# Rescheduling of the second column pair on the Vector engine: cross-attention evacuation, second LayerNorm, weight conversion and the first FFN units, with the matching ScalarE order

A Trainium2 kernel in raw Bass, reviewed for correctness before it was run.

## The reference

~~~python
import numpy as np
import jax
import jax.numpy as jnp
def _softmax(x, axis=-1):
    return jax.nn.softmax(x, axis=axis)
def _gelu(x):
    return jax.nn.gelu(x, approximate=True)
def _silu(x):
    return jax.nn.silu(x)
def _sigmoid(x):
    return jax.nn.sigmoid(x)
def _layernorm(x, axis=-1, eps=1e-05):
    m = jnp.mean(x, axis=axis, keepdims=True)
    v = jnp.var(x, axis=axis, keepdims=True)
    return (x - m) / jnp.sqrt(v + eps)
def _scatter_add(tgt, idx, src, axis=0):
    return tgt.at[idx].add(src)
def _segment_sum(src, seg, n):
    return jax.ops.segment_sum(src, seg, n)
kernel_name = 'mk_flamingo_gated_d1_seqx_r2_639a69'
def setup_inputs(seed: int=0):
    np.random.seed(seed)
    _w = jnp.asarray
    def _rec_inputs():
        import jax
        import jax.numpy as jnp
        _rk = jax.random.key(seed)
        x = -0.000125 + 0.9999 * jax.random.normal(jax.random.fold_in(_rk, 1), (2, 1024, 2048), jnp.float32)
        _lenS = 1024 - jax.random.randint(jax.random.fold_in(_rk, 7), (2,), 0, max(1, 1024 // 4) + 1, jnp.int32)
        _lenS2 = 2048 - jax.random.randint(jax.random.fold_in(_rk, 8), (2,), 0, max(1, 2048 // 4) + 1, jnp.int32)
        _ctx_4096P = jax.random.normal(jax.random.fold_in(_rk, 11), (2, 16, 2048), jnp.float32)
        _ctx_4096c = jax.random.dirichlet(jax.random.fold_in(_rk, 511), 0.3 * jnp.ones((16,), jnp.float32), (2, 2048))
        _ctx_4096t = jnp.einsum('bsk,bkd->bsd', _ctx_4096c, _ctx_4096P)
        _ctx_4096t = _ctx_4096t * jax.lax.rsqrt(jnp.mean(jnp.square(_ctx_4096t)) + 1e-12) * 0.953939
        ctx_4096 = -5.72187e-05 + 0.999849 * (_ctx_4096t + 0.3 * jax.random.normal(jax.random.fold_in(_rk, 611), (2, 2048, 2048), jnp.float32))
        _g = jax.random.normal(jax.random.fold_in(_rk, 9001), (2, 1), jnp.float32)
        _g = jnp.sign(_g) * jnp.maximum(jnp.abs(_g), 1.0) + (_g == 0) * 1.0
        g_xattn = _g[0]
        g_ffn = _g[1]
        return (x, ctx_4096, g_xattn, g_ffn)
    x, ctx_4096, g_xattn, g_ffn = _rec_inputs()
    def _L0_xattn_setup():
        import jax, jax.numpy as jnp
        import numpy as np
        QMIN = 0.0
        QMAX = 255.0
        def fake_quant(x, scale, zp):
            s = scale.reshape(())
            z = zp.reshape(())
            q = jnp.clip(jnp.round(x / s + z), QMIN, QMAX)
            return (q - z) * s
        key = jax.random.key(seed)
        k1, k2 = jax.random.split(key)
        B, M, K, N = (4, 1024, 2048, 2048)
        x1 = jax.random.normal(k1, (B, M, K), dtype=jnp.float32)
        x2 = jax.random.normal(k2, (B, K, N), dtype=jnp.float32)
        x1_scale = jnp.full((1,), 8.0 / 255.0, dtype=jnp.float32)
        x1_zp = jnp.full((1,), 128.0, dtype=jnp.float32)
        x2_scale = jnp.full((1,), 8.0 / 255.0, dtype=jnp.float32)
        x2_zp = jnp.full((1,), 128.0, dtype=jnp.float32)
        return {'x1': x1, 'x2': x2, 'x1_scale': x1_scale, 'x1_zp': x1_zp, 'x2_scale': x2_scale, 'x2_zp': x2_zp}
    _L0_xattn_all = _L0_xattn_setup()
    _L0_xattn_in = {k: v for k, v in _L0_xattn_all.items() if k in ('x1_scale', 'x1_zp', 'x2_scale', 'x2_zp')}
    del _L0_xattn_all
    def _L0_ffn_setup():
        import jax, jax.numpy as jnp
        import numpy as np
        EPS = 1e-05
        QN, QP = (-128.0, 127.0)
        key = jax.random.key(seed)
        kx, kw = jax.random.split(key)
        x = jax.random.normal(kx, (4, 1024, 2048), dtype=jnp.float32)
        weight = jax.random.normal(kw, (2048, 2048), dtype=jnp.float32)
        return {'x': x, 'weight': weight}
    _L0_ffn_all = _L0_ffn_setup()
    _L0_ffn_in = {k: v for k, v in _L0_ffn_all.items() if k in ('weight',)}
    del _L0_ffn_all
    return {'x': x, 'ctx_4096': ctx_4096, 'g_xattn': g_xattn, 'g_ffn': g_ffn, 'L0_xattn_x1_scale': _L0_xattn_in['x1_scale'], 'L0_xattn_x1_zp': _L0_xattn_in['x1_zp'], 'L0_xattn_x2_scale': _L0_xattn_in['x2_scale'], 'L0_xattn_x2_zp': _L0_xattn_in['x2_zp'], 'L0_ffn_weight': _L0_ffn_in['weight']}
def reference(x, ctx_4096, g_xattn, g_ffn, L0_xattn_x1_scale, L0_xattn_x1_zp, L0_xattn_x2_scale, L0_xattn_x2_zp, L0_ffn_weight):
    import jax
    import jax.numpy as jnp
    def _L0_xattn_ref(x1, x2, x1_scale, x1_zp, x2_scale, x2_zp):
        import jax, jax.numpy as jnp
        import numpy as np
        QMIN = 0.0
        QMAX = 255.0
        def fake_quant(x, scale, zp):
            s = scale.reshape(())
            z = zp.reshape(())
            q = jnp.clip(jnp.round(x / s + z), QMIN, QMAX)
            return (q - z) * s
        q1 = fake_quant(x1, x1_scale, x1_zp)
        q2 = fake_quant(x2, x2_scale, x2_zp)
        return jnp.matmul(q1, q2)
    def _L0_ffn_ref(x, weight):
        import jax, jax.numpy as jnp
        import numpy as np
        EPS = 1e-05
        QN, QP = (-128.0, 127.0)
        s = QP / jnp.clip(jnp.max(jnp.abs(x), axis=-1, keepdims=True), 1e-05, None)
        q = jnp.clip(jnp.round(x * s), QN, QP)
        xq = q / s
        scale_w = 1.0 / jnp.clip(jnp.mean(jnp.abs(weight)), EPS, None)
        tw = jnp.clip(jnp.round(weight * scale_w), -1.0, 1.0)
        out = jnp.einsum('bsi,oi->bso', xq, tw) / scale_w
        return out
    x = x + jnp.tanh(g_xattn[0]) * _L0_xattn_ref(_layernorm(x, axis=-1), ctx_4096, L0_xattn_x1_scale, L0_xattn_x1_zp, L0_xattn_x2_scale, L0_xattn_x2_zp)
    x = x + jnp.tanh(g_ffn[0]) * _L0_ffn_ref(_layernorm(x, axis=-1), L0_ffn_weight)
    return x
_drawn_inputs = setup_inputs
def setup_inputs(seed=0):
    import zlib
    import numpy as np
    out = dict(_drawn_inputs(seed))
    spreads = {}
    factors = {}
    for name, (base, spread) in spreads.items():
        noise = np.random.default_rng([zlib.crc32(name.encode()), seed]).standard_normal(out[name].shape)
        drawn = base * np.exp(spread * noise) if base else spread * noise
        out[name] = jnp.asarray(drawn.astype(out[name].dtype))
    for name, factor in factors.items():
        out[name] = (out[name] * factor).astype(out[name].dtype)
    return out
~~~

## The kernel before

This version passed the check below.

~~~python
import concourse.bass as bass
from concourse import mybir
from contextlib import ExitStack
def flamingo_gated_block(nc, x, ctx, g_xattn, g_ffn, s1, z1, s2, z2, weight, out):
    f32, bf16 = mybir.dt.float32, mybir.dt.bfloat16
    i8, i16, i32 = mybir.dt.int8, mybir.dt.int16, mybir.dt.int32
    ALU, ACT, AX = mybir.AluOpType, mybir.ActivationFunctionType, mybir.AxisListType
    P = 128
    B, S, D = x.shape
    M = S // P
    K = D // P
    NC = 512
    C = D // NC
    U = C * M
    KP = 2
    PIECES = K // KP
    PW = KP * NC
    NB = 4
    WT = D // P
    TP = 3
    HELD = WT // 2
    TPC = NC // P
    EPS, FLOOR, QP = 1e-5, 1e-5, 127.0
    assert K == WT and M == 2 * NB and K * P == D and ctx.shape == (B, D, D)
    def unit(b, ffn, c, m):
        return (2 * b + ffn) * U + (c // 2) * 2 * M + (m // NB) * 2 * NB + (c % 2) * NB + m % NB
    UPPER = C * PIECES
    AGAIN = UPPER + 2 * HELD
    LATER = AGAIN + 2 * HELD
    def ctx_item(piece):
        return piece if piece < UPPER else LATER + piece - UPPER
    def turn_ln1(b, m):
        return m if b == 0 else 4 * M + m
    def turn_ln2(b, m):
        return (M + m if m < NB else 2 * M + m) if b == 0 else 5 * M + m
    def turn_w(t):
        return M + NB + t if t < HELD else 2 * M + t
    def times(n):
        return sum(1 for i in range(n % TP, n + 1, TP) if not turn_w(HELD) <= i <= turn_w(WT - 1))
    def turned(n):
        return 16 * (n // 2 + 1)
    def again_item(t, half):
        return AGAIN + 2 * (t - HELD) + half
    LN1_OPS, LN2_OPS, PEAK_OPS = 8, 7, 6
    x_t = x.rearrange("b (m p) d -> (b m) p d", p=P)
    out_t = out.rearrange("b (m p) d -> (b m) p d", p=P)
    ctx_t = ctx.rearrange("b (g p i) n -> b g p i n", p=P, i=KP)
    w_t = weight.rearrange("(t p) i -> t p i", p=P)
    es = ExitStack()
    with es:
        def sb(name, shape, dt):
            return es.enter_context(nc.sbuf_tensor(name, shape, dt))
        def sem(name):
            return es.enter_context(nc.semaphore(name))
        h = sb("h", [P, M, D], f32)
        lhs = sb("lhs", [P, M, K, P], bf16)
        q2 = sb("q2", [P, 2, K, NC], bf16)
        tw = sb("tw", [P, C, K, NC], bf16)
        w_held = tw[:, :, :, :].rearrange("p c k n -> p (c k n)").bitcast(f32)
        ring = sb("ring", [P, NB, PW], f32)
        ctx_i8 = sb("ctx_i8", [P, NB, PW], i8)
        tile_i8 = sb("tile_i8", [P, TP, D], i8)
        turned_i8 = sb("turned_i8", [P, 2, D // 2], i16)
        smalls = sb("smalls", [P, 360], f32)
        taken = [0]
        def small(*shape):
            n = shape[0] * (shape[1] if len(shape) > 1 else 1)
            taken[0] += n
            ap = smalls[:, taken[0] - n:taken[0]]
            return ap.rearrange("p (a n) -> p a n", n=shape[1]) if len(shape) > 1 else ap
        raw = small(6)
        th = small(2)
        dz = small(2)
        inv_s = small(2)
        two_inv = small(1)
        gain1 = small(1)
        gate2 = small(1)
        minus_dz = small(2)
        rest = small(2, 2)
        parts = small(3).bitcast(bf16).rearrange("p (i z) -> p i z", z=2)
        odd = small(2)
        odd_sum = small(1)
        odd_zero = small(1).bitcast(i32)
        stats = small(M, 6 * C)
        a1, b1 = small(M), small(M)
        a2, b2 = small(M), small(M)
        half_amax = small(M)
        gain2 = small(M)
        mv, ve, sd, rs, tsd = ([small(2 if i == 0 else 1) for _ in range(2)] for i in range(5))
        hr1 = small(1)
        hr2, nb2 = small(M), small(M)
        amax = small(2)
        inv_amax = small(1)
        w_part = small(2 * HELD + HELD)
        w_sum = small(1)
        w_all = small(1)
        w_mean = small(1)
        w_scale = small(1)
        gate_w = small(1)
        acc = [es.enter_context(nc.psum_tensor(f"acc{i}", [P, NC], f32)) for i in range(NB)]
        spare = es.enter_context(nc.psum_tensor("spare", [P, D], f32))
        gates_in = sem("gates_in")
        quant_in = sem("quant_in")
        x0_in = [sem(f"x0_in{c}") for c in range(C)]
        x_in = [sem(f"x_in{j}") for j in range(NB)]
        ring_in = [sem(f"ring_in{j}") for j in range(NB)]
        held_in = [sem(f"held_in{t}") for t in range(HELD)]
        ring_used = [sem(f"ring_used{j}") for j in range(NB)]
        consts = sem("consts")
        zero_parts = sem("zero_parts")
        tanh_done = sem("tanh_done")
        ctx_ready = sem("ctx_ready")
        ln1 = sem("ln1")
        ln2 = sem("ln2")
        sqrt1 = sem("sqrt1")
        sqrt2 = sem("sqrt2")
        peak = sem("peak")
        half_ln = sem("half_ln")
        i8_ready = [sem(f"i8_ready{j}") for j in range(TP)]
        turn_done = [sem(f"turn_done{j}") for j in range(2)]
        lhs_x = sem("lhs_x")
        lhs_h = sem("lhs_h")
        tw_ready = sem("tw_ready")
        held_abs = sem("held_abs")
        w_steps = sem("w_steps")
        w_all_done = sem("w_all_done")
        acc_done = sem("acc_done")
        acc_free = sem("acc_free")
        gain2_done = sem("gain2_done")
        stored = [sem(f"stored{j}") for j in range(NB)]
        block = es.enter_context(nc.Block())
        def flat(ap):
            return ap.rearrange("p a n -> p (a n)")
        def converted(n):
            for b in range(B):
                for m in range(M):
                    if n == turn_ln1(b, m):
                        return lhs_x, b * M + m + 1
                    if n == turn_ln2(b, m):
                        return lhs_h, b * M + m + 1
            return tw_ready, next(t for t in range(WT) if n == turn_w(t)) + 1
        def pairs_apart(n):
            return turned_i8[:, n % 2, :].bitcast(i8).rearrange("p (g q i) -> p g i q", q=P, i=2)
        def landed(eng, i):
            eng.wait_ge(ring_in[i % NB], 16 * (i // NB + 1))
        def turn(eng, n):
            if n in (turn_ln2(0, 0), turn_ln1(1, 0), turn_ln2(1, 0)):
                eng.wait_ge(turn_done[(n - 1) % 2], turned(n - 1))
            if turn_w(HELD) <= n <= turn_w(WT - 1):
                for half in range(2):
                    i = again_item(n - turn_w(0) - NB, half)
                    eng.wait_ge(ring_used[i % NB], i // NB + 1)
            else:
                eng.wait_ge(i8_ready[n % TP], times(n))
            if n >= 2:
                eng.wait_ge(*converted(n - 2))
            eng.dma_start_transpose(turned_i8[:, n % 2, :].rearrange("p (g q) -> p g q", q=P),
                                    tile_i8[:, n % TP, :].bitcast(i16)).then_inc(turn_done[n % 2], 16)
        @block.sync
        def _(sp):
            loads = []
            def pace(landing, value, size):
                behind = 0
                for earlier, reached, its_size in reversed(loads):
                    if behind >= 2:
                        sp.wait_ge(earlier, reached)
                        break
                    behind += its_size
                loads.append((landing, value, size))
            def load_x(b, m):
                pace(x_in[m % NB], 32 * (2 * b + m // NB + (m % NB > 0)), 2)
                if m > NB:
                    sp.wait_ge(x_in[m % NB], 32 * (2 * b + 1))
                for cols in (slice(0, PW), slice(PW, D)):
                    sp.dma_start(h[:, m, cols], x_t[b * M + m][:, cols]).then_inc(x_in[m % NB], 16)
            def load_item(i, src):
                pace(ring_in[i % NB], 16 * (i // NB + 1), 1)
                if i >= NB:
                    sp.wait_ge(ring_used[i % NB], i // NB)
                place = ring[:, i % NB, :]
                sp.dma_start(place if len(src.shape) == 2 else place.rearrange("p (k n) -> p k n", k=KP),
                             src).then_inc(ring_in[i % NB], 16)
            def load_ctx(piece):
                b, c, p = piece // (C * PIECES), piece // PIECES % C, piece % PIECES
                load_item(ctx_item(piece), ctx_t[b, p, :, :, c * NC:(c + 1) * NC])
            def load_upper(first, n):
                load_item(first + n, w_t[HELD + n // 2][:, n % 2 * PW:(n % 2 + 1) * PW])
            def load_held(t):
                pace(held_in[t], 32, 2)
                for s in range(0, D, PW):
                    sp.dma_start(w_held[:, t * D + s:t * D + s + PW], w_t[t][:, s:s + PW]).then_inc(held_in[t], 16)
            def store(b, pair, m):
                cols = slice(pair * 2 * NC, (pair + 1) * 2 * NC)
                sp.wait_ge(acc_free, NB + 1 + unit(b, 1, 2 * pair + 1, m))
                sp.dma_start(out_t[b * M + m][:, cols], h[:, m, cols]).then_inc(stored[m % NB], 16)
            for c in range(C):
                sp.dma_start(h[:, 0, c * NC:(c + 1) * NC], x_t[0][:, c * NC:(c + 1) * NC]).then_inc(x0_in[c], 16)
            for n, v in enumerate((g_xattn, g_ffn)):
                sp.dma_start(raw[:, n:n + 1], v.rearrange("(a n) -> a n", a=1).to_broadcast([P, 1])).then_inc(gates_in, 16)
            def load_pieces(first, end):
                for piece in range(first, end):
                    load_ctx(piece)
            load_pieces(0, 2)
            load_x(0, 1)
            load_pieces(2, 4)
            load_x(0, 2)
            load_pieces(4, 7)
            load_x(0, 3)
            load_pieces(7, 12)
            load_x(0, 4)
            load_pieces(12, 16)
            for m in range(NB + 1, M):
                load_x(0, m)
            load_pieces(16, 20)
            for t in range(HELD):
                load_held(t)
            load_pieces(20, 32)
            for n in range(2 * HELD):
                load_upper(UPPER, n)
            for m in range(2):
                turn(sp, turn_ln2(0, m))
            for n in range(NB):
                load_upper(AGAIN, n)
            for m in range(2, NB):
                turn(sp, turn_ln2(0, m))
            for t in range(HELD):
                turn(sp, turn_w(t))
            for m in range(NB, M):
                turn(sp, turn_ln2(0, m))
            for t in range(HELD, WT):
                if t + 2 < WT:
                    for half in range(2):
                        load_upper(AGAIN, 2 * (t + 2 - HELD) + half)
                turn(sp, turn_w(t))
                if t % 2:
                    store(0, 0, t // 2 - NB)
            load_pieces(UPPER, UPPER + 2 * PIECES)
            for j in range(NB):
                store(0, 0, NB + j)
            for half in range(2):
                for j in range(NB + 1):
                    m = half * NB + j
                    if j < NB:
                        store(0, 1, m)
                    if j:
                        sp.wait_ge(stored[j - 1], 16 * (3 + half))
                        load_x(1, m - 1)
            load_pieces(UPPER + 2 * PIECES, UPPER + 4 * PIECES)
            for m in range(M):
                turn(sp, turn_ln2(1, m))
            with sp.Fori(0, 2) as pair:
                with sp.Fori(0, 2) as half:
                    for j in range(NB):
                        sp.wait_ge(acc_free, pair * (2 * M) + half * (2 * NB) + (NB + 1 + unit(1, 1, 1, j)))
                        cols = bass.ds(pair * (2 * NC), 2 * NC)
                        sp.dma_start(out_t[bass.ds(half * NB + (M + j), 1), :, cols].rearrange("o p d -> p (o d)"),
                                     flat(h[:, bass.ds(half * NB + j, 1), cols])).then_inc(stored[j], 16)
            for j in range(NB):
                sp.wait_ge(stored[j], 16 * B * 4)
        @block.gpsimd
        def _(pool):
            def quant(n, tile, scale, offset):
                if n >= TP:
                    pool.wait_ge(turn_done[(n - TP) % 2], turned(n - TP))
                nc.gpsimd.tensor_scalar(tile_i8[:, n % TP, :], tile, scale, offset,
                                        ALU.mult, ALU.add).then_inc(i8_ready[n % TP], 1)
            def quant1(b, m):
                pool.wait_ge(ln1, (b * M + m + 1) * LN1_OPS)
                quant(turn_ln1(b, m), h[:, m, :], a1[:, m:m + 1], b1[:, m:m + 1])
            def quant2(b, m):
                pool.wait_ge(peak, (b * M + m + 1) * PEAK_OPS)
                quant(turn_ln2(b, m), h[:, m, :], a2[:, m:m + 1], b2[:, m:m + 1])
            def ctx_quant(piece):
                i = ctx_item(piece)
                landed(pool, i)
                pool.wait_ge(ctx_ready, piece - (NB - 1))
                nc.gpsimd.tensor_scalar(ctx_i8[:, piece % NB, :], ring[:, i % NB, :], inv_s[:, 1:2], dz[:, 1:2],
                                        ALU.mult, ALU.add).then_inc(ring_used[i % NB], 1)
            def held_quant(t):
                quant(turn_w(t), w_held[:, t * D:(t + 1) * D], w_scale[:, 0:1], 0.0)
            def again_quant(t):
                n = turn_w(t)
                pool.wait_ge(turn_done[(n - TP) % 2], turned(n - TP))
                for half in range(2):
                    i = again_item(t, half)
                    landed(pool, i)
                    nc.gpsimd.tensor_scalar(tile_i8[:, n % TP, half * PW:(half + 1) * PW], ring[:, i % NB, :],
                                            w_scale[:, 0:1], 0.0, ALU.mult, ALU.add).then_inc(ring_used[i % NB], 1)
            def step(count, ins):
                count[0] += 1
                ins.then_inc(zero_parts, 1)
                pool.wait_ge(zero_parts, count[0])
            pool.wait_ge(consts, 1)
            G, n = nc.gpsimd, [0]
            step(n, G.tensor_scalar(minus_dz[:, :], dz[:, :], -1.0, 0.0, ALU.mult, ALU.add))
            step(n, G.tensor_copy(parts[:, 0, :], minus_dz[:, :]))
            step(n, G.tensor_tensor(rest[:, 0, :], minus_dz[:, :], parts[:, 0, :], ALU.subtract))
            step(n, G.tensor_copy(parts[:, 1, :], rest[:, 0, :]))
            step(n, G.tensor_tensor(rest[:, 1, :], rest[:, 0, :], parts[:, 1, :], ALU.subtract))
            step(n, G.tensor_copy(parts[:, 2, :], rest[:, 1, :]))
            step(n, G.tensor_tensor(odd[:, :], dz[:, :], dz[:, :], ALU.mult))
            step(n, G.tensor_tensor(odd_sum[:, :], odd[:, 0:1], odd[:, 1:2], ALU.add))
            step(n, G.tensor_scalar(odd_zero[:, :], odd_sum[:, :], 0.0, None, ALU.is_gt))
            for m in range(NB):
                quant1(0, m)
            for piece in range(PIECES, 2 * PIECES):
                ctx_quant(piece)
            for m in range(NB, M):
                quant1(0, m)
            for piece in range(2 * PIECES, 4 * PIECES):
                ctx_quant(piece)
            for m in range(NB - 1):
                quant2(0, m)
            pool.wait_ge(w_steps, 1)
            nc.gpsimd.partition_all_reduce(w_all[:, :], w_sum[:, :], P, bass.bass_isa.ReduceOp.add).then_inc(w_all_done, 1)
            quant2(0, NB - 1)
            pool.wait_ge(w_steps, 3)
            for t in range(1, HELD, 2):
                held_quant(t)
            for m in range(NB, M):
                quant2(0, m)
            for t in range(HELD + 1, WT, 2):
                again_quant(t)
            for piece in range(4 * PIECES, 6 * PIECES):
                ctx_quant(piece)
            for m in range(M):
                quant1(1, m)
            for piece in range(6 * PIECES, 8 * PIECES):
                ctx_quant(piece)
            for m in range(M):
                quant2(1, m)
        @block.scalar
        def _(act):
            for n, v in enumerate((z1, z2, s1, s2)):
                act.dma_start(raw[:, 2 + n:3 + n], v.rearrange("(a n) -> a n", a=1).to_broadcast([P, 1])).then_inc(quant_in, 16)
            act.wait_ge(gates_in, 2 * 16)
            nc.scalar.activation(th[:, :], raw[:, 0:2], ACT.Tanh).then_inc(tanh_done, 1)
            def ctx_quant(piece):
                i = ctx_item(piece)
                landed(act, i)
                if piece >= NB:
                    act.wait_ge(ctx_ready, piece - (NB - 1))
                nc.scalar.activation(ctx_i8[:, piece % NB, :], ring[:, i % NB, :], ACT.Identity,
                                     bias=dz[:, 1:2], scale=inv_s[:, 1:2]).then_inc(ring_used[i % NB], 1)
            def ctx_bf(piece):
                i, chunk, p = ctx_item(piece), piece // PIECES, piece % PIECES
                act.wait_ge(ring_used[i % NB], i // NB + 1)
                if chunk >= 2:
                    act.wait_ge(acc_done, unit((chunk - 2) // C, 0, (chunk - 2) % C, M - 1) + 1)
                nc.scalar.activation(flat(q2[:, chunk % 2, p * KP:(p + 1) * KP, :]), ctx_i8[:, piece % NB, :],
                                     ACT.Copy).then_inc(ctx_ready, 1)
            def ctx_pieces(first, end):
                ctx_quant(first)
                for piece in range(first, end):
                    if piece + 1 < end:
                        ctx_quant(piece + 1)
                    ctx_bf(piece)
            def ctx_chunk(chunk):
                for p in range(PIECES):
                    ctx_bf(chunk * PIECES + p)
            def deviation1(b, m):
                act.wait_ge(ln1, (b * M + m) * LN1_OPS + 3)
                nc.scalar.activation(sd[0][:, :], ve[0][:, :], ACT.Sqrt).then_inc(sqrt1, 1)
            def deviation2(b, m):
                act.wait_ge(ln2, (b * M + m) * LN2_OPS + 3)
                nc.scalar.activation(sd[1][:, :], ve[1][:, :], ACT.Sqrt).then_inc(sqrt2, 1)
            def halve(b, m):
                t = b * M + m
                act.wait_ge(ln2, (t + 1) * LN2_OPS)
                if t == 0:
                    act.wait_ge(held_abs, HELD)
                for s in range(2):
                    if t:
                        act.wait_ge(peak, (t - 1) * PEAK_OPS + s + 1)
                    cols = slice(s * PW, (s + 1) * PW)
                    nc.scalar.activation(spare[:, cols], h[:, m, cols], ACT.Identity,
                                         bias=nb2[:, m:m + 1], scale=hr2[:, m:m + 1]).then_inc(half_ln, 1)
            def ln_h_bf(b, m):
                n = turn_ln2(b, m)
                act.wait_ge(turn_done[n % 2], turned(n))
                act.wait_ge(acc_done, unit(b, 0, C - 1, m) + 1)
                nc.scalar.activation(lhs[:, m, :, :].rearrange("p (g i) q -> p g i q", i=2), pairs_apart(n),
                                     ACT.Copy).then_inc(lhs_h, 1)
            def upper_sum(*halves):
                for n in halves:
                    i = UPPER + n
                    landed(act, i)
                    place = ring[:, i % NB, :]
                    nc.scalar.activation(place, place, ACT.Abs, accum_out=w_part[:, n:n + 1]).then_inc(ring_used[i % NB], 1)
            def held_sum(t):
                act.wait_ge(held_in[t], 32)
                if t:
                    act.wait_ge(held_abs, t)
                nc.scalar.activation(spare[:, :], w_held[:, t * D:(t + 1) * D], ACT.Abs,
                                     accum_out=w_part[:, 2 * HELD + t:2 * HELD + t + 1]).then_inc(held_abs, 1)
            def held_quant(t):
                n = turn_w(t)
                act.wait_ge(turn_done[(n - TP) % 2], turned(n - TP))
                act.wait_ge(w_steps, 3)
                nc.scalar.activation(tile_i8[:, n % TP, :], w_held[:, t * D:(t + 1) * D], ACT.Identity,
                                     scale=w_scale[:, 0:1]).then_inc(i8_ready[n % TP], 1)
            def again_quant(t):
                n = turn_w(t)
                act.wait_ge(turn_done[(n - TP) % 2], turned(n - TP))
                for half in range(2):
                    i = again_item(t, half)
                    landed(act, i)
                    nc.scalar.activation(tile_i8[:, n % TP, half * PW:(half + 1) * PW], ring[:, i % NB, :], ACT.Identity,
                                         scale=w_scale[:, 0:1]).then_inc(ring_used[i % NB], 1)
            deviation1(0, 0)
            ctx_pieces(0, 2)
            turn(act, turn_ln1(0, 0))
            deviation1(0, 1)
            ctx_pieces(2, 4)
            turn(act, turn_ln1(0, 1))
            deviation1(0, 2)
            ctx_pieces(4, 7)
            turn(act, turn_ln1(0, 2))
            deviation1(0, 3)
            ctx_pieces(7, 8)
            turn(act, turn_ln1(0, 3))
            for piece in range(8, 12):
                ctx_bf(piece)
            deviation1(0, 4)
            for piece in range(12, 16):
                ctx_bf(piece)
            for m in range(NB + 1, M):
                deviation1(0, m)
                turn(act, turn_ln1(0, m - 1))
            turn(act, turn_ln1(0, M - 1))
            for t in range(HELD - 2):
                held_sum(t)
            ctx_chunk(2)
            for t in range(HELD - 2, HELD):
                held_sum(t)
            ctx_chunk(3)
            upper_sum(*range(6))
            for m in range(NB):
                deviation2(0, m)
                upper_sum(6 + 3 * m)
                halve(0, m)
                upper_sum(*range(7 + 3 * m, min(9 + 3 * m, 2 * HELD)))
            for m in range(2):
                ln_h_bf(0, m)
            held_quant(0)
            ln_h_bf(0, 2)
            held_quant(2)
            ln_h_bf(0, 3)
            for m in range(NB, M):
                deviation2(0, m)
                halve(0, m)
                if m < M - 2:
                    held_quant(2 * (m - NB) + 4)
            for m in range(NB, M):
                ln_h_bf(0, m)
            for t in range(HELD, WT, 2):
                again_quant(t)
            ctx_chunk(4)
            ctx_chunk(5)
            for half in range(2):
                for j in range(NB):
                    m = half * NB + j
                    deviation1(1, m)
                    if j:
                        turn(act, turn_ln1(1, m - 1))
                turn(act, turn_ln1(1, m))
            ctx_chunk(6)
            ctx_chunk(7)
            for m in range(M):
                deviation2(1, m)
                halve(1, m)
                if m >= 2:
                    ln_h_bf(1, m - 2)
            for m in range(M - 2, M):
                ln_h_bf(1, m)
        @block.tensor
        def _(pe):
            pe.wait_ge(zero_parts, 9)
            other_zero = pe.value_load(odd_zero[0:1, 0:1], min_val=0, max_val=1)
            def zero_point_terms(bank, m, cc):
                with pe.Fori(0, K) as k:
                    mk = lhs[:, bass.ds(m, 1), bass.ds(k, 1), :].rearrange("p a b n -> p (a b n)")
                    ck = q2[:, bass.ds(cc, 1), bass.ds(k, 1), :].rearrange("p a b n -> p (a b n)")
                    ones = [[parts[:, i, z:z + 1] for i in range(3)] for z in range(2)]
                    for i in range(3):
                        nc.tensor.matmul(bank, ones[0][i].to_broadcast([P, P]), ck, start=False, stop=False)
                        nc.tensor.matmul(bank, mk, ones[1][i].to_broadcast([P, NC]), start=False, stop=False)
                        for o in range(3):
                            nc.tensor.matmul(bank, ones[0][i].to_broadcast([P, P]), ones[1][o].to_broadcast([P, NC]),
                                             start=False, stop=False)
            for b in range(B):
                with pe.Fori(0, 2) as pair, pe.Fori(0, 2) as half, pe.Fori(0, 2) as cc:
                    for j in range(NB):
                        m = half * NB + j
                        pe.wait_ge(lhs_x, half * NB + (b * M + j + 1))
                        pe.wait_ge(acc_free, pair * (2 * M) + half * (2 * NB) + cc * NB + (unit(b, 0, 0, j) + 1))
                        for k in range(K):
                            if j == 0 and k % KP == 0:
                                pe.wait_ge(ctx_ready, pair * (2 * PIECES) + cc * PIECES + (b * C * PIECES + k // KP + 1))
                            if k == K - 1:
                                with pe.If(other_zero != 0):
                                    zero_point_terms(acc[j][:, :], m, cc)
                            done = nc.tensor.matmul(acc[j][:, :], flat(lhs[:, bass.ds(m, 1), k, :]), flat(q2[:, bass.ds(cc, 1), k, :]),
                                                    start=(k == 0), stop=(k == K - 1))
                        done.then_inc(acc_done, 1)
                with pe.Fori(0, 2) as pair, pe.Fori(0, 2) as half, pe.Fori(0, 2) as cc:
                    for j in range(NB):
                        m = half * NB + j
                        if b == 0 and j == 0:
                            pe.wait_ge(tw_ready, pair * (2 * TPC) + cc * TPC + TPC)
                        pe.wait_ge(lhs_h, half * NB + (b * M + j + 1))
                        pe.wait_ge(acc_free, pair * (2 * M) + half * (2 * NB) + cc * NB + (unit(b, 1, 0, j) + 1))
                        for k in range(K):
                            done = nc.tensor.matmul(acc[j][:, :], flat(lhs[:, bass.ds(m, 1), k, :]),
                                                    flat(tw[:, bass.ds(pair * 2 + cc, 1), k, :]),
                                                    start=(k == 0), stop=(k == K - 1))
                        done.then_inc(acc_done, 1)
        @block.vector
        def _(dve):
            V = nc.vector
            def step(count, s, ins):
                count[0] += 1
                ins.then_inc(s, 1)
                dve.wait_ge(s, count[0])
            V.memset(gate_w[:, :], 0.0).then_inc(acc_free, NB)
            dve.wait_ge(quant_in, 4 * 16)
            n_const = [0]
            step(n_const, consts, V.tensor_scalar(dz[:, :], raw[:, 2:4], -128.0, None, ALU.add))
            step(n_const, consts, V.reciprocal(inv_s[:, :], raw[:, 4:6]))
            step(n_const, consts, V.tensor_scalar(two_inv[:, :], inv_s[:, 0:1], 2.0, None, ALU.mult))
            def gains():
                dve.wait_ge(tanh_done, 1)
                n = n_const
                step(n, consts, V.tensor_scalar(gain1[:, :], th[:, 0:1], raw[:, 4:5], raw[:, 5:6], ALU.mult, ALU.mult))
                step(n, consts, V.tensor_scalar(gate2[:, :], th[:, 1:2], 2.0 / QP, None, ALU.mult))
            def half_rstd(n, s, i, out, done, count):
                dve.wait_ge(done, count)
                step(n, s, V.reciprocal(rs[i][:, :], sd[i][:, :]))
                step(n, s, V.scalar_tensor_tensor(out=tsd[i][:, :], in0=rs[i][:, :], scalar=ve[i][:, 0:1],
                                                  in1=sd[i][:, :], op0=ALU.mult, op1=ALU.add))
                step(n, s, V.reciprocal(out, tsd[i][:, :]))
            def ln_x_var(b, m):
                if b or m:
                    dve.wait_ge(x_in[m % NB], 32 * (2 * b + m // NB + (1 if m % NB else 0)))
                n = [(b * M + m) * LN1_OPS]
                for c in range(C):
                    if b == m == 0:
                        dve.wait_ge(x0_in[c], 16)
                    last = V.bn_stats(stats[:, m, 6 * c:6 * c + 6], h[:, m, c * NC:(c + 1) * NC])
                step(n, ln1, last)
                step(n, ln1, V.bn_aggr(mv[0][:, :], stats[:, m, :]))
                step(n, ln1, V.tensor_scalar(ve[0][:, :], mv[0][:, 1:2], EPS, None, ALU.add))
            def ln_x_scale(b, m):
                n = [(b * M + m) * LN1_OPS + 3]
                half_rstd(n, ln1, 0, hr1[:, :], sqrt1, b * M + m + 1)
                step(n, ln1, V.tensor_scalar(a1[:, m:m + 1], hr1[:, :], two_inv[:, 0:1], None, ALU.mult))
                step(n, ln1, V.scalar_tensor_tensor(out=b1[:, m:m + 1], in0=mv[0][:, 0:1], scalar=a1[:, m:m + 1], in1=dz[:, 0:1],
                                                    op0=ALU.mult, op1=ALU.subtract, reverse1=True))
            def ln_h_var(b, m):
                n = [(b * M + m) * LN2_OPS + 1]
                dve.wait_ge(ln2, n[0])
                step(n, ln2, V.bn_aggr(mv[1][:, :], stats[:, m, :]))
                step(n, ln2, V.tensor_scalar(ve[1][:, :], mv[1][:, 1:2], EPS, None, ALU.add))
            def ln_h_scale(b, m):
                n = [(b * M + m) * LN2_OPS + 3]
                half_rstd(n, ln2, 1, hr2[:, m:m + 1], sqrt2, b * M + m + 1)
                step(n, ln2, V.tensor_scalar(nb2[:, m:m + 1], mv[1][:, 0:1], hr2[:, m:m + 1], -1.0, ALU.mult, ALU.mult))
            def ln_h_max(b, m):
                t = b * M + m
                for s in range(2):
                    dve.wait_ge(half_ln, 2 * t + s + 1)
                    V.tensor_reduce(amax[:, s:s + 1], spare[:, s * PW:(s + 1) * PW], AX.X, ALU.max,
                                    apply_absolute_value=True).then_inc(peak, 1)
            def ln_h_peak(b, m):
                n = [(b * M + m) * PEAK_OPS + 2]
                dve.wait_ge(peak, n[0])
                step(n, peak, V.scalar_tensor_tensor(out=half_amax[:, m:m + 1], in0=amax[:, 0:1], scalar=FLOOR / 2,
                                                     in1=amax[:, 1:2], op0=ALU.max, op1=ALU.max))
                step(n, peak, V.reciprocal(inv_amax[:, :], half_amax[:, m:m + 1]))
                step(n, peak, V.tensor_scalar(a2[:, m:m + 1], hr2[:, m:m + 1], inv_amax[:, 0:1], QP, ALU.mult, ALU.mult))
                step(n, peak, V.tensor_scalar(b2[:, m:m + 1], nb2[:, m:m + 1], inv_amax[:, 0:1], QP, ALU.mult, ALU.mult))
            def ln_x_bf(b, m):
                n = turn_ln1(b, m)
                dve.wait_ge(turn_done[n % 2], turned(n))
                V.tensor_copy(lhs[:, m, :, :].rearrange("p (g i) q -> p g i q", i=2), pairs_apart(n)).then_inc(lhs_x, 1)
            def weight_bf(t):
                c = t // TPC
                if t % TPC == 0:
                    for n in (turn_w(2 * c), turn_w(2 * c + 1)):
                        dve.wait_ge(i8_ready[n % TP], times(n))
                n = turn_w(t)
                dve.wait_ge(turn_done[n % 2], turned(n))
                V.tensor_scalar(tw[:, c, :, t % TPC * P:(t % TPC + 1) * P].rearrange("p (g i) q -> p g i q", i=2),
                                pairs_apart(n), 1.0, -1.0, ALU.min, ALU.max).then_inc(tw_ready, 1)
            def add_xattn(b, c, m):
                u = unit(b, 0, c, m)
                hc = h[:, m, c * NC:(c + 1) * NC]
                dve.wait_ge(acc_done, u + 1)
                V.scalar_tensor_tensor(out=hc, in0=acc[m % NB][:, :], scalar=gain1[:, 0:1], in1=hc,
                                       op0=ALU.mult, op1=ALU.add).then_inc(acc_free, 1)
                dve.wait_ge(acc_free, u + NB + 1)
                last = V.bn_stats(stats[:, m, 6 * c:6 * c + 6], hc)
                if c == C - 1:
                    last.then_inc(ln2, 1)
            def add_ffn(b, c, m, u=None):
                if u is None:
                    u, hc, gain = unit(b, 1, c, m), h[:, m, c * NC:(c + 1) * NC], gain2[:, m:m + 1]
                    bank = acc[m % NB]
                    if c == 0:
                        V.tensor_scalar(gain, half_amax[:, m:m + 1], gate_w[:, 0:1], None, ALU.mult).then_inc(gain2_done, 1)
                        dve.wait_ge(gain2_done, b * M + m + 1)
                dve.wait_ge(acc_done, u + 1)
                V.scalar_tensor_tensor(out=hc, in0=bank[:, :], scalar=gain, in1=hc,
                                       op0=ALU.mult, op1=ALU.add).then_inc(acc_free, 1)
            w_n = [0]
            def weight_sum():
                dve.wait_ge(held_abs, HELD)
                for j in range(NB):
                    dve.wait_ge(ring_used[j], AGAIN // NB)
                step(w_n, w_steps, V.tensor_reduce(w_sum[:, :], w_part[:, :], AX.X, ALU.add))
            def weight_scale():
                dve.wait_ge(w_all_done, 1)
                step(w_n, w_steps, V.tensor_scalar(w_mean[:, :], w_all[:, :], 1.0 / (D * D), EPS, ALU.mult, ALU.max))
                step(w_n, w_steps, V.reciprocal(w_scale[:, :], w_mean[:, :]))
                step(w_n, w_steps, V.tensor_scalar(gate_w[:, :], w_mean[:, :], gate2[:, 0:1], None, ALU.mult))
            A, Z = range(NB), range(NB, M)
            def second_pair(b):
                for half in (A, Z):
                    for m in half:
                        add_xattn(b, 2, m)
                        if m == NB:
                            if b == 0:
                                weight_scale()
                            ln_h_max(b, m - 1)
                            ln_h_peak(b, m - 1)
                    for m in half:
                        add_xattn(b, 3, m)
                        ln_h_var(b, m)
                        if m % NB:
                            ln_h_max(b, m - 1)
                        ln_h_scale(b, m)
                        if m % NB:
                            ln_h_peak(b, m - 1)
                        if b == 0 and m == NB - 1:
                            weight_sum()
                        if b == 0 and NB <= m < NB + 2:
                            weight_bf(2 * (m - NB))
                            weight_bf(2 * (m - NB) + 1)
                        if b == 0 and m >= NB + 2:
                            weight_bf(m - 2)
                ln_h_max(b, M - 1)
                ln_h_peak(b, M - 1)
            def ln_x(b, m):
                ln_x_var(b, m)
                ln_x_scale(b, m)
            for m in A:
                ln_x(0, m)
                if m == 0:
                    gains()
                else:
                    ln_x_bf(0, m - 1)
            add_xattn(0, 0, 0)
            ln_x_bf(0, NB - 1)
            ln_x_var(0, 4)
            add_xattn(0, 0, 1)
            ln_x_scale(0, 4)
            add_xattn(0, 0, 2)
            ln_x_var(0, 5)
            add_xattn(0, 0, 3)
            ln_x_scale(0, 5)
            ln_x_var(0, 6)
            ln_x_bf(0, 4)
            ln_x_scale(0, 6)
            add_xattn(0, 1, 0)
            ln_x_var(0, 7)
            add_xattn(0, 1, 1)
            ln_x_scale(0, 7)
            ln_x_bf(0, 5)
            add_xattn(0, 1, 2)
            ln_x_bf(0, 6)
            add_xattn(0, 1, 3)
            ln_x_bf(0, 7)
            for c in (0, 1):
                for m in Z:
                    add_xattn(0, c, m)
            second_pair(0)
            for m in A:
                add_ffn(0, 0, m)
                if m < 2:
                    weight_bf(HELD - 2 + m)
            for m in A:
                add_ffn(0, 1, m)
                weight_bf(HELD + m)
            for m in Z:
                add_ffn(0, 0, m)
                weight_bf(HELD + m)
            for m in Z:
                add_ffn(0, 1, m)
            for c in (2, 3):
                for m in A:
                    add_ffn(0, c, m)
            for m in Z:
                add_ffn(0, 2, m)
                ln_x(1, m - NB)
                if m >= NB + 2:
                    ln_x_bf(1, m - NB - 2)
            for m in Z:
                add_ffn(0, 3, m)
                if m < NB + 2:
                    ln_x_bf(1, m - NB + 2)
            for m in A[:NB - 1]:
                add_xattn(1, 0, m)
            ln_x_var(1, NB)
            add_xattn(1, 0, NB - 1)
            ln_x_scale(1, NB)
            ln_x_var(1, NB + 1)
            add_xattn(1, 1, 0)
            ln_x_scale(1, NB + 1)
            ln_x_var(1, NB + 2)
            add_xattn(1, 1, 1)
            ln_x_scale(1, NB + 2)
            ln_x_bf(1, NB)
            ln_x_var(1, NB + 3)
            add_xattn(1, 1, 2)
            ln_x_scale(1, NB + 3)
            ln_x_bf(1, NB + 1)
            add_xattn(1, 1, 3)
            ln_x_bf(1, NB + 2)
            add_xattn(1, 0, NB)
            ln_x_bf(1, NB + 3)
            for m in Z[1:]:
                add_xattn(1, 0, m)
            for m in Z:
                add_xattn(1, 1, m)
            second_pair(1)
            for half in (A, Z):
                for c in (0, 1):
                    for m in half:
                        add_ffn(1, c, m)
            for half in (A, Z):
                for c in (2, 3):
                    for m in half:
                        add_ffn(1, c, m)
_INS = ["x", "ctx_4096", "g_xattn", "g_ffn", "L0_xattn_x1_scale", "L0_xattn_x1_zp", "L0_xattn_x2_scale",
        "L0_xattn_x2_zp", "L0_ffn_weight"]
def kernel(**inputs):
    import numpy as np
    import concourse.bacc as bacc
    from concourse.bass_utils import run_bass_kernel_spmd
    nc = bacc.Bacc("TRN2", target_bir_lowering=False, num_devices=1, dynamic_dma_scratch_size=64)
    arrays, args = {}, []
    for name in _INS:
        a = np.ascontiguousarray(inputs[name])
        arrays[f"in_{name}"] = a
        args.append(nc.dram_tensor(f"in_{name}", a.shape, mybir.dt.from_np(a.dtype), kind="ExternalInput").ap())
    shape = np.asarray(inputs["x"]).shape
    out = nc.dram_tensor("out", shape, mybir.dt.float32, kind="ExternalOutput").ap()
    flamingo_gated_block(nc, args[0], args[1], args[2], args[3], args[4], args[5], args[6], args[7], args[8], out)
    return run_bass_kernel_spmd(nc, [arrays], core_ids=[0]).results[0]["out"]
~~~

## The change

The change lets the first batch's FFN matmuls start sooner. In the upper half, all `add_xattn(0, 3, m)` evacuations run first, interleaved with conversion of weight tiles 0 to 3. The second LayerNorm of those row blocks then runs interleaved with weight tiles 4 to 7 and the first four FFN evacuations. ScalarE quantises its held weight tile before the halving pass of the same row block, so that tile is not held behind that pass. In batch 1 one FFN evacuation fills the wait for the last row maximum.

~~~diff
--- before.py
+++ after.py
@@ -447,11 +447,11 @@
             held_quant(2)
             ln_h_bf(0, 3)
             for m in range(NB, M):
                 deviation2(0, m)
-                halve(0, m)
                 if m < M - 2:
                     held_quant(2 * (m - NB) + 4)
+                halve(0, m)
             for m in range(NB, M):
                 ln_h_bf(0, m)
             for t in range(HELD, WT, 2):
                 again_quant(t)
@@ -623,34 +623,18 @@
                 step(w_n, w_steps, V.tensor_scalar(w_mean[:, :], w_all[:, :], 1.0 / (D * D), EPS, ALU.mult, ALU.max))
                 step(w_n, w_steps, V.reciprocal(w_scale[:, :], w_mean[:, :]))
                 step(w_n, w_steps, V.tensor_scalar(gate_w[:, :], w_mean[:, :], gate2[:, 0:1], None, ALU.mult))
             A, Z = range(NB), range(NB, M)
-            def second_pair(b):
-                for half in (A, Z):
-                    for m in half:
-                        add_xattn(b, 2, m)
-                        if m == NB:
-                            if b == 0:
-                                weight_scale()
-                            ln_h_max(b, m - 1)
-                            ln_h_peak(b, m - 1)
-                    for m in half:
-                        add_xattn(b, 3, m)
-                        ln_h_var(b, m)
-                        if m % NB:
-                            ln_h_max(b, m - 1)
-                        ln_h_scale(b, m)
-                        if m % NB:
-                            ln_h_peak(b, m - 1)
-                        if b == 0 and m == NB - 1:
-                            weight_sum()
-                        if b == 0 and NB <= m < NB + 2:
-                            weight_bf(2 * (m - NB))
-                            weight_bf(2 * (m - NB) + 1)
-                        if b == 0 and m >= NB + 2:
-                            weight_bf(m - 2)
-                ln_h_max(b, M - 1)
-                ln_h_peak(b, M - 1)
+            def ln_h_step(b, m):
+                ln_h_var(b, m)
+                if m % NB:
+                    ln_h_max(b, m - 1)
+                ln_h_scale(b, m)
+                if m % NB:
+                    ln_h_peak(b, m - 1)
+            def ln_h_last(b, m):
+                ln_h_max(b, m)
+                ln_h_peak(b, m)
             def ln_x(b, m):
                 ln_x_var(b, m)
                 ln_x_scale(b, m)
             for m in A:
@@ -682,13 +666,27 @@
             ln_x_bf(0, 7)
             for c in (0, 1):
                 for m in Z:
                     add_xattn(0, c, m)
-            second_pair(0)
             for m in A:
-                add_ffn(0, 0, m)
-                if m < 2:
-                    weight_bf(HELD - 2 + m)
+                add_xattn(0, 2, m)
+            for m in A:
+                add_xattn(0, 3, m)
+                ln_h_step(0, m)
+            weight_sum()
+            add_xattn(0, 2, NB)
+            weight_scale()
+            ln_h_last(0, NB - 1)
+            for m in Z[1:]:
+                add_xattn(0, 2, m)
+            for m in Z:
+                add_xattn(0, 3, m)
+                weight_bf(m - NB)
+            for m in Z:
+                ln_h_step(0, m)
+                weight_bf(m)
+                add_ffn(0, 0, m - NB)
+            ln_h_last(0, M - 1)
             for m in A:
                 add_ffn(0, 1, m)
                 weight_bf(HELD + m)
             for m in Z:
@@ -731,13 +729,29 @@
             for m in Z[1:]:
                 add_xattn(1, 0, m)
             for m in Z:
                 add_xattn(1, 1, m)
-            second_pair(1)
-            for half in (A, Z):
-                for c in (0, 1):
-                    for m in half:
-                        add_ffn(1, c, m)
+            for m in A:
+                add_xattn(1, 2, m)
+            for m in A:
+                add_xattn(1, 3, m)
+                ln_h_step(1, m)
+            add_xattn(1, 2, NB)
+            ln_h_last(1, NB - 1)
+            for m in Z[1:]:
+                add_xattn(1, 2, m)
+            for m in Z:
+                add_xattn(1, 3, m)
+                ln_h_step(1, m)
+            add_ffn(1, 0, 0)
+            ln_h_last(1, M - 1)
+            for m in A[1:]:
+                add_ffn(1, 0, m)
+            for m in A:
+                add_ffn(1, 1, m)
+            for c in (0, 1):
+                for m in Z:
+                    add_ffn(1, c, m)
             for half in (A, Z):
                 for c in (2, 3):
                     for m in half:
                         add_ffn(1, c, m)
~~~

## The check

The check is the build for the chip, then a run in the instruction-level simulator with its race detector on. The run must end, and the outputs must be finite and agree with the reference within bounds. The ways it can end:

A. it passes
B. a data race: two accesses to the same memory (SBUF, PSUM or DRAM) that nothing orders, a PSUM bank conflict among them
C. a semaphore race: a wait that different increments can meet, or an increment or clear that is not ordered with a wait and can change what the wait sees
D. deadlock or hang: instructions wait on each other for ever, whether the build finds the cycle, the simulator stops, or the run times out
E. NaN or inf turns up in an output or on the way
F. wrong values: finite, but they differ from the reference by more than the check allows
G. a read of memory that was never written or still holds another tile's data, or an access out of bounds
H. the build refuses the kernel: no space, an operand or instruction that the hardware rules do not allow, or a check of the builder such as low-precision accumulation
I. the chip stops the program with an error

## The review, before the run

**PSUM banks and `acc_free` order.** `unit()` orders work as pair, half, cc, j.
- The new batch-0 order gives units 16–19, 20–23, 24–27, 28–31, then `add_ffn(0, 0, 0..3)` = 32–35 and `add_ffn(0, 1, A)` = 36–39.
- Batch 1 also stays monotone.
- The counter still names the right bank. Safe.

**Deadlock.**
- `weight_bf(0..3)` need turns 12–15. These need `lhs_h` ≥ 3 and 4, then `tw_ready` ≥ 1 and 2, all produced earlier.
- `held_quant(4)` waits for turn 13 and `held_quant(6)` for turn 15. Both turns complete without `halve(0, 4)` or `halve(0, 5)`.
- Turns 20 and 21 need `tw_ready` 7 and 8, from `weight_bf(6)` and `weight_bf(7)`.
- `add_ffn(0, 0, 0)` needs `tw_ready` 4 and `lhs_h` 1, both already reached.
- In batch 1, `add_ffn(1, 0, 0)` before `ln_h_last(1, 7)` needs `lhs_h` 9.
- No cycle found.

**Weight overlay.** `tw` chunk c covers held tiles 2c and 2c+1. The `i8_ready` waits in `weight_bf` still guard it, and tiles are converted in order 0..15. Safe.

**`peak`, `half_ln`, `spare`.** Two reductions and four steps per row block still run in row order, and `halve` waits on the preceding maximum. Safe on these counters.

**`ln2`, the place that deserves the least trust.** Each row block owns `LN2_OPS = 7` increments. The first comes from the last column's `add_xattn`: `if c == C - 1: last.then_inc(ln2, 1)`. The other six come from `ln_h_var` and `ln_h_scale`. All thresholds assume the seven increments of one m finish before the first of the next.

The old code did this, and batch 1 still does. The new batch-0 upper half does not. It runs four `add_xattn(0, 3, m)` in a row, then four `ln_h_step(0, m)`, with thresholds unchanged.

After half A, `ln2` = 28. The four `bn_stats` take it to 29, 30, 31, 32 before any `ln_h_var` of that half.

- `deviation2(0, 4)` waits for `4 * 7 + 3 = 31`, meant to follow the write of `ve[1]`. The `bn_stats` of m = 6 now meets it.
- ScalarE is already there: `weight_bf(1)` needs turn 13, which needs `ln_h_bf(0, 3)`, the ScalarE instruction just before.
- So its `Sqrt` reads `ve[1]` of m = 3. VectorE later writes `ve[1]` for m = 4 with no wait that covers this read. None of its waits in between, `turn_done` 14 and 15 and `acc_done` among them, follows that `Sqrt`. The read and write are unordered.
- VectorE's own steps lose their fences. `bn_aggr` into `mv[1]` raises `ln2` to 33, while its `step` waits only for 30. The next `tensor_scalar` reads `mv[1]` without a completion wait. The Trainium skill's "VectorE: DVE Perf Modes" says the pipeline drain does not make such a same-engine read safe.
- `halve(0, 4)` waits for 35, now reached after the first `reciprocal`, before `hr2[:, 4]` and `nb2[:, 4]` have ever been written. It could therefore read memory that was never written.
- `deviation2(0, 5)` waits for 38, already met when `ln_h_scale(0, 4)` ends.
- `deviation2(0, 6)` waits for 45, met after `bn_aggr` but before `ve`.
- The lead over the intended count is 3, 2, 1, 0 for m = 4..7, so only m = 7 is right.

**Which symptom comes first.** All `ln2` increments come from VectorE in program order, so the increment meeting each wait is determined. That makes unordered accesses more likely than a semaphore-race report. The conflict on `mv[1]` or `ve[1]` precedes the early `halve`, which needs 35 after `ve` gives 34. A stale `sd` alone might be partly repaired by the `rs * ve + sd` refinement, so a values failure is less likely to show first.

**Shapes, dtypes, space.** No allocation or operand form changed, so there is no reason for the build to refuse the kernel.

Chances: A 1%, B 75%, C 9%, D 2%, E 4%, F 4%, G 4%, H 0.5%, I 0.5%.

Forecast: B

## The result

The version failed with a data race.

~~~text
RaceCondition: Single-core race (core 0)
READ(smalls) without proper synchronization with prior op WRITE(smalls) which is DVE instruction #223, but this READ is only synchronized with DVE instructions through #220.
Prior Instruction I-4814 : DVE BNStatsAggregate wait:S[ln2]>=29 out=[dt.float32@smalls_set+270:[[360, 128], [1, 2]]] in=[dt.float32@smalls_set+124:[[360, 128], [1, 24]]]  update:S[ln2]++1
Current Instruction I-4816 : DVE TensorScalarPtr wait:S[ln2]>=30 out=[dt.float32@smalls_set+273:[[360, 128], [1, 1]]] in=[dt.float32@smalls_set+271:[[360, 128], [1, 1]], 0.00001] op0=AluOpType.add reverse0=False op1=AluOpType.bypass reverse1=False apply_transpose=False is_tensor_scalar_addr=False is_scalar_tensor_tensor=False is_tensor_tensor_scan=False negate_second_output=False  update:S[ln2]++1
~~~

## The repair

A later version passed the same check. Against the failing version:

~~~diff
--- before.py
+++ after.py
@@ -41,7 +41,7 @@
         return 16 * (n // 2 + 1)
     def again_item(t, half):
         return AGAIN + 2 * (t - HELD) + half
-    LN1_OPS, LN2_OPS, PEAK_OPS = 8, 7, 6
+    LN1_OPS, LN2_OPS, PEAK_OPS = 8, 6, 6
     x_t = x.rearrange("b (m p) d -> (b m) p d", p=P)
     out_t = out.rearrange("b (m p) d -> (b m) p d", p=P)
     ctx_t = ctx.rearrange("b (g p i) n -> b g p i n", p=P, i=KP)
@@ -112,6 +112,7 @@
         ctx_ready = sem("ctx_ready")
         ln1 = sem("ln1")
         ln2 = sem("ln2")
+        row_done = sem("row_done")
         sqrt1 = sem("sqrt1")
         sqrt2 = sem("sqrt2")
         peak = sem("peak")
@@ -362,7 +363,7 @@
                 act.wait_ge(ln1, (b * M + m) * LN1_OPS + 3)
                 nc.scalar.activation(sd[0][:, :], ve[0][:, :], ACT.Sqrt).then_inc(sqrt1, 1)
             def deviation2(b, m):
-                act.wait_ge(ln2, (b * M + m) * LN2_OPS + 3)
+                act.wait_ge(ln2, (b * M + m) * LN2_OPS + 2)
                 nc.scalar.activation(sd[1][:, :], ve[1][:, :], ACT.Sqrt).then_inc(sqrt2, 1)
             def halve(b, m):
                 t = b * M + m
@@ -557,12 +558,12 @@
                 step(n, ln1, V.scalar_tensor_tensor(out=b1[:, m:m + 1], in0=mv[0][:, 0:1], scalar=a1[:, m:m + 1], in1=dz[:, 0:1],
                                                     op0=ALU.mult, op1=ALU.subtract, reverse1=True))
             def ln_h_var(b, m):
-                n = [(b * M + m) * LN2_OPS + 1]
-                dve.wait_ge(ln2, n[0])
+                n = [(b * M + m) * LN2_OPS]
+                dve.wait_ge(row_done, b * M + m + 1)
                 step(n, ln2, V.bn_aggr(mv[1][:, :], stats[:, m, :]))
                 step(n, ln2, V.tensor_scalar(ve[1][:, :], mv[1][:, 1:2], EPS, None, ALU.add))
             def ln_h_scale(b, m):
-                n = [(b * M + m) * LN2_OPS + 3]
+                n = [(b * M + m) * LN2_OPS + 2]
                 half_rstd(n, ln2, 1, hr2[:, m:m + 1], sqrt2, b * M + m + 1)
                 step(n, ln2, V.tensor_scalar(nb2[:, m:m + 1], mv[1][:, 0:1], hr2[:, m:m + 1], -1.0, ALU.mult, ALU.mult))
             def ln_h_max(b, m):
@@ -601,7 +602,7 @@
                 dve.wait_ge(acc_free, u + NB + 1)
                 last = V.bn_stats(stats[:, m, 6 * c:6 * c + 6], hc)
                 if c == C - 1:
-                    last.then_inc(ln2, 1)
+                    last.then_inc(row_done, 1)
             def add_ffn(b, c, m, u=None):
                 if u is None:
                     u, hc, gain = unit(b, 1, c, m), h[:, m, c * NC:(c + 1) * NC], gain2[:, m:m + 1]
~~~

## Which parts matter

Each of these was run through the same check:

- the repair without its part at lines 44 to 44 (from `LN1_OPS, LN2_OPS, PEAK_OPS = 8, 7, 6`) of the failing version: deadlocked ("DeadlockException: Deadlock detected! / simulate(): machine quiescent with 9 timeline(s) still parked — deadlock: /   core 0 I-1181: parked on SemWait { wait: SyncWait { sync_type: semaphore, id: 131, ant_name: Some("ln2"), wait_mode: sem_ge_imm, wait_value: Some(9), wait_reg: None }, receive_overhead_ns: 8 }")
- the repair without its part at lines 365 to 365 (from `act.wait_ge(ln2, (b * M + m) * LN2_OPS + 3)`) of the failing version: deadlocked ("DeadlockException: Deadlock detected! / simulate(): machine quiescent with 12 timeline(s) still parked — deadlock: /   core 0 I-1169: parked on SemWait { wait: SyncWait { sync_type: semaphore, id: 131, ant_name: Some("ln2"), wait_mode: sem_ge_imm, wait_value: Some(3), wait_reg: None }, receive_overhead_ns: 8 }")
- the repair without its part at lines 560 to 561 (from `n = [(b * M + m) * LN2_OPS + 1]`) of the failing version: deadlocked ("DeadlockException: Deadlock detected! / simulate(): machine quiescent with 10 timeline(s) still parked — deadlock: /   core 0 I-1169: parked on SemWait { wait: SyncWait { sync_type: semaphore, id: 131, ant_name: Some("ln2"), wait_mode: sem_ge_imm, wait_value: Some(2), wait_reg: None }, receive_overhead_ns: 8 }")
- the repair without its part at lines 565 to 565 (from `n = [(b * M + m) * LN2_OPS + 3]`) of the failing version: deadlocked ("DeadlockException: Deadlock detected! / simulate(): machine quiescent with 8 timeline(s) still parked — deadlock: /   core 0 I-1173: parked on SemWait { wait: SyncWait { sync_type: semaphore, id: 131, ant_name: Some("ln2"), wait_mode: sem_ge_imm, wait_value: Some(6), wait_reg: None }, receive_overhead_ns: 4 }")
- the repair without its part at lines 604 to 604 (from `last.then_inc(ln2, 1)`) of the failing version: deadlocked ("DeadlockException: Deadlock detected! / simulate(): machine quiescent with 10 timeline(s) still parked — deadlock: /   core 0 I-1169: parked on SemWait { wait: SyncWait { sync_type: semaphore, id: 131, ant_name: Some("ln2"), wait_mode: sem_ge_imm, wait_value: Some(2), wait_reg: None }, receive_overhead_ns: 8 }")
- only the part of the repair at lines 44 to 44 (from `LN1_OPS, LN2_OPS, PEAK_OPS = 8, 7, 6`) of the failing version: failed with a data race, as before

## Why

**The fault.** `ln2` was one counter with two kinds of producer. The last column's evacuation raised it through `last.then_inc(ln2, 1)`. The six operations of `ln_h_var` and `ln_h_scale` raised it through `step`. Every threshold, such as `n = [(b * M + m) * LN2_OPS + 1]`, assumes that the seven increments of one row block are finished before the next block's first.

The old `second_pair` kept that order, and the new batch-1 code still does. The new batch-0 upper half splits it. One loop runs `add_xattn(0, 3, m)` for m = 4..7, and only the next loop runs `ln_h_step(0, m)`.

**The arithmetic.** After m = 0..3, `ln2` is 28. The four `bn_stats` raise it to 32 before any `bn_aggr` of the upper half.

For m = 4 the code starts at n = 29:
- `bn_aggr` waits for 29 and raises the count to 33.
- Its `step` waits for 30, which the `bn_stats` of m = 5 had already supplied.
- The `tensor_scalar` that reads `mv[1][:, 1:2]` therefore starts with no wait on the `bn_aggr` that writes it.

The message shows this pair. The waits are `S[ln2]>=29` and `S[ln2]>=30`. The input at `smalls` column 124 is 28 + 4 * 24, the `stats` of m = 4. The output at column 270 is `mv[1]`, the read at 271 is its second element, and 273 is `ve[1]`.

Counting back from #223, #222 is the conversion of `weight_bf(3)`, #221 the `bn_stats` of m = 7, and #220 that block's evacuation. Of the waits before the `tensor_scalar`, the evacuation's `acc_free` wait reaches furthest into VectorE's own work; `S[ln2]>=30` reaches no further than the `bn_stats` of m = 5. That fits "only synchronized with DVE instructions through #220".

The surplus is 3 for m = 4, then 2, 1 and 0.

**The repair.** `last.then_inc(row_done, 1)` takes the early producer off `ln2`, and `ln_h_var` waits for `row_done`. `ln2` is then raised only by the six operations, in row order, so each value names one operation again. `bn_aggr` can still run long after its `bn_stats`. This cures the ordering rather than silencing the check.

The remaining edits renumber to six: `LN2_OPS`, `deviation2`, and the starting counts in `ln_h_var` and `ln_h_scale`. The runs show that they go together:
- `LN2_OPS` alone still raced.
- Leaving `LN2_OPS` at 7 deadlocks. VectorE's `step` after the `bn_aggr` of m = 1 waits for 8 with the count at 7. Its `tensor_scalar` comes later in code, so ScalarE's `deviation2(0, 1)` waits for 9.
- With the old `deviation2`, VectorE raises 2 and then waits for `sqrt2`, while ScalarE waits for 3 before the `Sqrt` that raises it.
- With the old `ln_h_var`, VectorE waits for 1 before its first `bn_aggr`, and nothing else raises `ln2`. ScalarE waits for 2.
- With the old `ln_h_scale` count, the first `reciprocal` gives 3 and its `step` waits for 4. The rest of `ln_h_scale` lies behind it, so `halve(0, 0)` waits for 6.
- With `bn_stats` still on `ln2`, VectorE waits for `row_done`, which nothing raises. ScalarE waits for 2 with the count at 1.

The moved `halve`, the new weight conversions and the batch-1 order are unchanged in the passing version, so they are not at fault.

**Not settled.** `deviation2(0, 4)` waits for 31, met by the `bn_stats` of m = 6, and `halve(0, 4)` waits for 35, met after the first `reciprocal`. By the same arithmetic both could run early, but the run stopped at the VectorE pair. Restoring the old interleaving should also remove the fault; not run.

## On a chip

It would probably do harm: the Trainium skill's "VectorE: DVE Perf Modes" reports stale reads on trn2 between consecutive Vector operations with no semaphore between them, so the variance could be an older row block's. The page did not measure this exact pair. By the code's counts, ScalarE's early `Sqrt` and `halve` could also use old or unwritten values.

## The review in hindsight

The review was right in letter and cause. The deciding step was to count `ln2` over the split loops: "The four `bn_stats` take it to 29, 30, 31, 32 before any `ln_h_var` of that half." From that it derived the reported pair: "`bn_aggr` into `mv[1]` raises `ln2` to 33, while its `step` waits only for 30."

One small looseness remains. It named "The conflict on `mv[1]` or `ve[1]`" as first without choosing. The `tensor_scalar` both reads `mv[1]` and writes `ve[1]`, and the tool reported its read of `mv[1]`. The forecast did not depend on the choice.

## What to carry to other kernels

When a schedule change moves one producer of a shared counting semaphore ahead of the others, recount every threshold on that semaphore, including the waits an engine places on its own previous operation. A value then no longer says which operation has finished, and surplus increments satisfy a wait too early. Give the operation that must move freely its own semaphore, and renumber all thresholds of the old one together: in the runs above, each of the five renumbering or rerouting edits left out led to a deadlock.
